# A change to a kernel

A Trainium2 kernel in raw Bass. Each change is traced through the code before it is run; then its result is given, and at the end why.

## The inputs

The reference program's inputs, by name, type and shape:

~~~text
x: float32 [16, 128, 256]
ctx_512: float32 [16, 128, 64]
L0_attn_conv_w: float32 [8192, 1, 4]
L0_attn_w_qkv: float32 [256, 8192]
L0_attn_w_z: float32 [256, 4096]
L0_attn_w_b: float32 [256, 32]
L0_attn_w_a: float32 [256, 32]
L0_attn_w_out: float32 [4096, 256]
L0_attn_dt_bias: float32 [32]
L0_attn_A_log: float32 [32]
L0_attn_norm_w: float32 [128]
L0_ffn_Wr: float32 [256, 7]
L0_ffn_br: float32 [7]
L0_ffn_gate_bias: float32 [7]
L0_ffn_Wup: float32 [7, 256, 256]
L0_ffn_bup: float32 [7, 256]
L0_ffn_Wgate: float32 [7, 256, 256]
L0_ffn_bgate: float32 [7, 256]
L0_ffn_Wdown: float32 [7, 256, 256]
L0_ffn_bdown: float32 [7, 256]
L0_ffn_Wsu: float32 [256, 256]
L0_ffn_bsu: float32 [256]
L0_ffn_Wsg: float32 [256, 256]
L0_ffn_bsg: float32 [256]
L0_ffn_Wsd: float32 [256, 256]
L0_ffn_bsd: float32 [256]
~~~

## The kernel

This version passes the check below. Parts that the changes do not touch are left out, as marked.

~~~python
import concourse.bass as bass
from concourse import mybir
from contextlib import ExitStack
B, S, H = 16, 128, 256
HV, HK = 32, 16
NSTEP = 4 * HK
LAG3, LAG4 = 8, 9
EARLY = 5
SLOTS = 9
RING = 12
NT = NSTEP + LAG4
NEG = -1.0e30
C_ONE, C_NW, C_M2, C_MQ, C_M1, C_PH, C_MH = 0, 1, 2, 3, 7, 9, 13
C_NK, C_R2, C_SK, C_NQ, C_SS, C_RR, C_XS = 24, 32, 144, 48, 96, 112, 128
C_DT, C_AL = 144, 176
W_KQ, W_V, W_Z = 0, 512, 1024
Q_BUP, Q_BGT, Q_WR, Q_BR, Q_GB, Q_W8, Q_MK = 0, 16, 32, 48, 56, 64, 72
Q_ST, Q_AG, Q_RS = 96, 192, 224
Q_MX, Q_RC, Q_XO = 256, 288, 320
Q_G, Q_BG, Q_F1, Q_F2, Q_T, Q_S, Q_P = 576, 608, 640, 672, 704, 736, 768
Q_ST2, Q_AG2, Q_RS2 = 832, 844, 848
XB, UB, SB = 4096, 16384, 17408
INV_OPS = 39
SEMS = """ld_x ld_small ld_kq ld_v ld_z ld_wo0 ld_wo1 ld_rows0 ld_rows1 ld_ctx ld_c st_rows st_out
st_x ld_xb st_t st_tn ld_tt ld_ta tn
cst idn xt_ps x_raw x_hi x_lo ba_ps ab pre sp gcum gt_ps
hi_kq lo_kq hi_v lo_v hi_z lo_z wo_scaled
kq_proj kq_tap3 kq_conv kq_silu sq norms nk r2 sk kq_mm kqs bp
dec dec_exp inv
ti_init zeros u1 u1_sb t64 t64_sb tt64 tt64_sb u2 u2_sb tt128 tt128_sb
z_mm z_silu v_proj v_tap3 v_conv v_silu v_tr vv d_mm delta o_mm og ss xs rr on on_tr on_T out_mm y_add
ln_s ln_a ln_v ln_pow x1 cc bias_tr bias_T ctx_rep x1_tr x1_T kb
score smax exp w_tr wt_act wt_dve pv att ln0 pow0 ln1 pow1
x2_tr x2_T gate_mm route route_exp p_tr p_T bias_mm y_bias
up u gate g_silu glu down y_exp""".split()
MIXED = ("s0 v5 s1 v6 ua0 v7 s2 s3 r2 ua1 s4 s5 ub0 s6 s7 ub1 r0 n ga0 ga1 r3 w0 w1 gb0 gb1 r1 w2 w3 r4 da0 w4 v0 "
# ... lines 37 to 58 left out
def decoder_layer(nc, x, ctx_kv, conv_w, w_qkv, w_z, w_b, w_a, w_out, dt_bias, a_log, norm_w,
# ... lines 60 to 63 left out
    ALU = mybir.AluOpType
    ACT = mybir.ActivationFunctionType
    AX = mybir.AxisListType
    st = ExitStack()
    with st:
        width = {}
        def sb(name, *dims):
            n = 1
            for d in dims:
                n *= d
            t = st.enter_context(nc.sbuf_tensor(name, [128, n], f32))
            width[name] = n
            return t
        def at(t, off, dims, p0=0, pn=128):
            w = width[t.name]
            return bass.AP(t, p0 * w + off, [[w, pn]] + [list(d) for d in dims])
        PS = [st.enter_context(nc.psum_tensor(f"ps{i}", [128, 512], f32)) for i in range(8)]
        for i in range(8):
            width[PS[i].name] = 512
        def ps(i, off=0, dims=((1, 512),), p0=0, pn=128):
            return at(PS[i], off, dims, p0, pn)
        sem = {k: st.enter_context(nc.semaphore("s_" + k)) for k in SEMS}
        sem_e = [st.enter_context(nc.semaphore(f"s_ld_e{e8}")) for e8 in range(8)]
        ld_rows = [sem["ld_rows0"], sem["ld_rows1"]]
        ld_wo = [sem["ld_wo0"], sem["ld_wo1"]]
        scratch = nc.dram_tensor("decay_rows", [HV, B, S], f32).ap()
        x_scr = nc.dram_tensor("x_blocks", [2, 4, 32, 32, 32], f32).ap()
        tt_scr = nc.dram_tensor("tt_blocks", [2, 4, 32, 32, 32], f32).ap()
        tn_scr = nc.dram_tensor("tn_blocks", [2, 4, 32, 32, 32], f32).ap()
        Y = sb("Y", B, H)
        BP = sb("BP", SLOTS, 8, 2, 128)
        TTF = sb("TTF", 8, 128)
        TA = sb("TA", 8, 64)
        U1 = sb("U1", 8, 32)
        U2 = sb("U2", 8, 64)
        WO = sb("WO", 2, 2, 256)
        EB = sb("EB", 2, 2, 4, 128)
        A1 = sb("A1", 2, 4, 128)
        A2 = sb("A2", 2, 4, 128)
        SQ = sb("SQ", 4, 2, 128)
        SZ = sb("SZ", 2, 4, 2, 128)
        DL = sb("DL", 8, 128)
        X = sb("X", 32, 32)
        TI = sb("TI", 32, 32)
        TM = sb("TM", 1024)
        UT = sb("UT", 256)
        HJ = sb("HJ", B, HV)
        CW = sb("CW", 64, 4)
        IDN = sb("IDN", 128)
        TRI = sb("TRI", 128)
        SM = sb("SM", 208)
        with ExitStack() as first:
            def sbr(name, n, dt=f32r):
                t = first.enter_context(nc.sbuf_tensor(name, [128, n], dt))
                width[name] = n
                return t
            XH, XL = sbr("XH", 4096), sbr("XL", 4096)
            WH, WL = sbr("WH", 1536), sbr("WL", 1536)
            WR = sbr("WR", 1536, f32)
            VV = sbr("VV", 1024, f32)
        KB = sb("KB", 32, 128)
        SC = sb("SC", 32, 128)
        WT = sb("WT", 32, 128)
        full = [[1, 1024]]
        idn = at(IDN, 0, [[1, 128]])
        one = at(SM, C_ONE, [[1, 1]])
        pr8 = range(8)
        def q(off, dims, p0=0, pn=128):
            return at(A1, off, dims, p0, pn)
        def kq_buf(n):
            return A2 if n < 6 and n % 2 else A1
        def z_half(m, i):
            return at(SZ, (m % 2) * 1024 + i * 512, [[1, 512]])
        def slot(n, off, dims, p0=0, pn=128):
            return at(BP, (n % SLOTS) * 2048 + off, dims, p0, pn)
        def y_row(b):
            return at(Y, b * 256, [[1, 256]])
        def x2_buf(g):
            return (A2, SZ)[g % 2]
        def u_buf(idx, off, dims):
            return at(BP, UB + off, dims) if idx % 2 == 0 else at(DL, off, dims)
        def s_buf(idx, off, dims):
            return at(SQ, off, dims) if idx % 2 == 0 else at(BP, SB + off, dims)
        def we(e8, part):
            return XB + e8 * 1536 + part * 512
        with nc.Block() as block:
            @block.sync
            def _(sp):
# ... lines 152 to 155 left out
                sp.dma_start(at(CW, 0, [[4, 64], [1, 4]]),
                             conv_w.rearrange("(t p) o k -> p t (o k)", p=128)).then_inc(sem["ld_small"], 16)
                sp.dma_start(at(SM, C_NW, [[1, 1]]), norm_w.rearrange("(p o) -> p o", o=1)).then_inc(sem["ld_small"], 16)
                sp.dma_start(at(SM, C_DT, [[1, 32]]),
                             dt_bias.rearrange("(o n) -> o n", o=1).broadcast_to([128, 32])).then_inc(sem["ld_small"], 16)
                sp.dma_start(at(SM, C_AL, [[1, 32]]),
                             a_log.rearrange("(o n) -> o n", o=1).broadcast_to([128, 32])).then_inc(sem["ld_small"], 16)
                def load_kq(hk):
                    if hk:
                        sp.wait_ge(sem["lo_kq"], hk)
                    for i, c in enumerate((HK * 128 + hk * 128, hk * 128)):
                        sp.dma_start(at(WR, W_KQ + i * 128, [[256, 2], [1, 128]]),
                                     w_qkv[:, c:c + 128].rearrange("(k p) n -> p k n", p=128)).then_inc(sem["ld_kq"], 16)
                def load_v(hk):
                    c = 2 * HK * 128 + 2 * hk * 128
                    if hk:
                        sp.wait_ge(sem["lo_v"], hk)
                    sp.dma_start(at(WR, W_V, [[256, 2], [1, 256]]),
                                 w_qkv[:, c:c + 256].rearrange("(k p) n -> p k n", p=128)).then_inc(sem["ld_v"], 16)
                def load_z(hk):
                    if hk:
                        sp.wait_ge(sem["lo_z"], hk)
                    else:
                        sp.wait_ge(sem["ba_ps"], 2)
                    sp.dma_start(at(WR, W_Z, [[256, 2], [1, 256]]),
                                 w_z[:, hk * 256:hk * 256 + 256].rearrange("(k p) n -> p k n", p=128)).then_inc(sem["ld_z"], 16)
                def load_wo(hk):
                    if hk >= 2:
                        sp.wait_ge(sem["out_mm"], 2 * (4 * (hk - 2) + 3) + 2)
                    sp.dma_start(at(WO, (hk % 2) * 512, [[256, 2], [1, 256]]),
                                 w_out[hk * 256:hk * 256 + 256, :].rearrange("(v p) n -> p v n", p=128)).then_inc(ld_wo[hk % 2], 16)
                def store_x(n):
                    j, g = divmod(n, 4)
                    sp.wait_ge(sem["bp"], 2 * n + 2)
                    if j >= 2:
                        sp.wait_ge(sem["ld_xb"], 16 * (j - 1))
                    for c in range(4):
                        sp.dma_start(x_scr[j % 2, c, 8 * g:8 * g + 8].rearrange("i s t -> s i t"),
                                     slot(n, 32 * c, [[256, 8], [1, 32]], 32 * c, 32)).then_inc(sem["st_x"], 16)
                def load_x(j):
                    sp.wait_ge(sem["st_x"], 256 * (j + 1))
                    if j:
                        sp.wait_ge(sem["inv"], INV_OPS * j)
                    sp.dma_start(at(X, 0, full), x_scr[j % 2].rearrange("c i s t -> (c i) (s t)")).then_inc(sem["ld_xb"], 16)
                def store_t(j):
                    sp.wait_ge(sem["inv"], INV_OPS * (j + 1))
                    if j >= 2:
                        sp.wait_ge(sem["ld_tt"], 256 * (j - 1))
                    sp.dma_start(tt_scr[j % 2].rearrange("c i s t -> (c i) (s t)"), at(TI, 0, full)).then_inc(sem["st_t"], 16)
                    sp.wait_ge(sem["tn"], j + 1)
                    if j >= 2:
                        sp.wait_ge(sem["ld_ta"], 192 * (j - 1))
                    sp.dma_start(tn_scr[j % 2].rearrange("c i s t -> (c i) (s t)"), at(TM, 0, full)).then_inc(sem["st_tn"], 16)
                def load_ta(m):
                    j, g = divmod(m, 4)
                    if g == 0:
                        sp.wait_ge(sem["st_tn"], 16 * (j + 1))
                    if m:
                        sp.wait_ge(sem["u2"], m)
                    for c, off in enumerate((0, 32, 0)):
                        sp.dma_start(at(TA, off, [[64, 8], [1, 32]], 32 * c, 32),
                                     tn_scr[j % 2, c, 8 * g:8 * g + 8].rearrange("i s t -> s i t")).then_inc(sem["ld_ta"], 16)
                def load_tt(m):
                    j, g = divmod(m, 4)
                    if g == 0:
                        sp.wait_ge(sem["st_t"], 16 * (j + 1))
                    if m:
                        sp.wait_ge(sem["d_mm"], 2 * m)
                    else:
                        sp.wait_ge(sem["zeros"], 1)
                    for c in range(4):
                        sp.dma_start(at(TTF, 32 * c, [[128, 8], [1, 32]], 32 * c, 32),
                                     tt_scr[j % 2, c, 8 * g:8 * g + 8].rearrange("i s t -> s i t")).then_inc(sem["ld_tt"], 16)
                def load_rows(n):
                    hk, g = divmod(n, 4)
                    if n >= 2:
                        sp.wait_ge(sem["bp"], 2 * (n - 2) + 2)
                    for v in range(2):
                        h = 2 * hk + v
                        sp.dma_start(at(EB, (n % 2) * 1024 + v * 512, [[1, 512]]),
                                     scratch[h:h + 1, 4 * g:4 * g + 4, :].rearrange("o b t -> o (b t)").broadcast_to([128, 512])
                                     ).then_inc(ld_rows[n % 2], 16)
# ... lines 238 to 277 left out
                        sp.wait_ge(sem["kq_mm"], 2 * NSTEP)
                        sp.wait_ge(sem["bp"], 2 * NSTEP)
# ... lines 280 to 302 left out
            def _(pool):
                cst = sem["cst"]
                def select(ap, pattern, base, cm, fill, op, then):
                    pool.wait_ge(cst, then - 1)
                    pool.affine_select(out=ap, in_=ap, compare_op=op, fill=fill, base=base, pattern=pattern,
                                       channel_multiplier=cm).then_inc(cst, 1)
                def split_lo(name, off, j):
                    pool.wait_ge(sem["hi_" + name], j + 1)
                    pool.tensor_tensor(at(WL, off, [[1, 512]]), at(WR, off, [[1, 512]]), at(WH, off, [[1, 512]]).bitcast(f32),
                                       ALU.subtract).then_inc(sem["lo_" + name], 1)
                def scale_wo(hk):
                    w = at(WO, (hk % 2) * 512, [[1, 512]])
                    pool.wait_ge(ld_wo[hk % 2], 16 * (hk // 2 + 1))
                    if hk == 0:
                        pool.wait_ge(sem["ld_small"], 96)
                    pool.tensor_scalar(w, w, at(SM, C_NW, [[1, 1]]), 1.0, ALU.mult, ALU.mult).then_inc(sem["wo_scaled"], 1)
                def decay(n):
                    hk, g = divmod(n, 4)
# ... lines 321 to 325 left out
                    pool.tensor_tensor(ap3, ap3, at(HJ, 4 * g * 32 + 2 * hk, [[1, 2], [32, 4], [0, 128]]),
                                       ALU.add).then_inc(sem["dec"], 1)
                    ap2 = at(EB, o, [[128, 8], [1, 128]])
                    pool.wait_ge(sem["dec"], 2 * n + 1)
                    pool.affine_select(out=ap2, in_=ap2, compare_op=ALU.is_ge, fill=NEG, base=0, pattern=[[0, 8], [1, 128]],
                                       channel_multiplier=-1).then_inc(sem["dec"], 1)
                def block_keys(b):
                    for hf in range(2):
                        pool.wait_ge(sem["x1_T"], 2 * b + 2)
                        if b:
                            pool.wait_ge(sem["score"], 8 * b)
                        else:
                            pool.wait_ge(sem["d_mm"], 2 * NSTEP)
                            pool.wait_ge(sem["cc"], 3)
                        pool.tensor_tensor(at(KB, hf * 2048, [[128, 16], [1, 128]]),
                                           at(X, 512 + (b % 2) * 256 + hf * 128, [[0, 16], [1, 128]]),
                                           q(Q_MK, [[1, 16], [0, 128]]), ALU.mult).then_inc(sem["kb"], 1)
                pool.memset(idn, 0.0).then_inc(cst, 1)
                select(idn, [[-1, 128]], 0, 1, 1.0, ALU.not_equal, 2)
                pool.memset(at(TRI, 0, [[1, 128]]), 1.0).then_inc(cst, 1)
                select(at(TRI, 0, [[1, 128]]), [[1, 128]], 0, -1, 0.0, ALU.is_ge, 4)
                pool.memset(one, 1.0).then_inc(cst, 1)
                pool.memset(at(SM, C_M2, [[1, 1]]), 1.0).then_inc(cst, 1)
                select(at(SM, C_M2, [[1, 1]]), [[0, 1]], -64, 1, 0.0, ALU.is_ge, 7)
                pool.memset(at(SM, C_PH, [[1, 4]]), 0.5).then_inc(cst, 1)
                pool.memset(at(SM, C_MH, [[1, 8]]), -0.5).then_inc(cst, 1)
                pool.wait_ge(cst, 9)
                split_lo("kq", W_KQ, 0)
                split_lo("v", W_V, 0)
                scale_wo(0)
                for n in range(NT):
# ... lines 357 to 359 left out
                    if n % 4 == 3 and n + 1 < NSTEP:
                        split_lo("kq", W_KQ, n // 4 + 1)
                    if s1:
                        buf = kq_buf(n)
                        pool.wait_ge(sem["kq_silu"], n + 1)
                        if n:
                            pool.wait_ge(sem["bp"], 2 * n)
                        pool.tensor_tensor(at(SQ, 0, full), at(buf, 0, full), at(buf, 0, full), ALU.mult).then_inc(sem["sq"], 1)
                        pool.wait_ge(sem["nk"], 2 * n + 1)
                        if n >= 8:
                            pool.wait_ge(sem["vv"], 4 * (n - 8) + 4)
                        pool.tensor_tensor(at(SM, C_SK + (n % 8) * 4, [[1, 4]]), at(SM, C_NK, [[1, 4]]),
                                           at(SM, C_PH, [[1, 4]]), ALU.pow).then_inc(sem["sk"], 1)
                    if sv and vn % 4 == 3 and vn + 1 < NSTEP:
                        split_lo("v", W_V, vn // 4 + 1)
# ... lines 375 to 385 left out
                    if s3:
                        xs, rr, szp = at(SM, C_XS, [[1, 8]]), at(SM, C_RR, [[1, 8]]), at(SZ, (m % 2) * 1024, [[128, 8], [1, 128]])
                        xs2 = at(SM, C_XS, [[2, 4], [1, 2]])
                        pool.wait_ge(sem["ss"], m + 1)
                        pool.tensor_scalar(xs, at(SM, C_SS, [[1, 8]]), 1.0 / 128, 1.0, ALU.mult, ALU.mult).then_inc(sem["xs"], 1)
                        pool.wait_ge(sem["xs"], 2 * m + 1)
                        pool.wait_ge(sem["nk"], 2 * m + 2)
                        pool.tensor_tensor(xs2, xs2, at(SM, C_NQ + (m % RING) * 4, [[1, 4], [0, 2]]), ALU.add).then_inc(sem["xs"], 1)
                        pool.wait_ge(sem["xs"], 2 * m + 2)
                        pool.tensor_tensor(rr, xs, at(SM, C_MH, [[1, 8]]), ALU.pow).then_inc(sem["rr"], 1)
                        pool.wait_ge(sem["rr"], m + 1)
                        pool.tensor_tensor(szp, szp, at(SM, C_RR, [[1, 8], [0, 128]]), ALU.mult).then_inc(sem["on"], 1)
                    if NSTEP - 4 <= k < NSTEP:
                        g = k % 4
# ... lines 400 to 402 left out
                    if m == NSTEP - 2:
                        mk = q(Q_MK, [[1, 16]])
                        pool.wait_ge(sem["bp"], 2 * NSTEP)
                        pool.memset(at(EB, 8, [[9, 128]]), 1.0)
                        pool.wait_ge(sem["kq_mm"], 2 * NSTEP)
                        pool.memset(mk, 1.0).then_inc(sem["cc"], 1)
                        pool.wait_ge(sem["cc"], 1)
# ... lines 410 to 421 left out
                for kind, a, i in mixed_steps():
# ... lines 423 to 428 left out
                    elif kind == "f":
                        for b in range(4 * a, 4 * a + 4):
                            rs = q(Q_RS2 + 50 + b % 4, [[1, 1]])
                            pool.wait_ge(sem["ln1"], 4 * b + 3)
                            pool.tensor_tensor(rs, rs, at(SM, C_MH, [[1, 1]]), ALU.pow).then_inc(sem["pow1"], 1)
            @block.scalar
            def _(act):
                def split_hi(name, off, j):
                    act.wait_ge(sem["ld_" + name], (32 if name == "kq" else 16) * (j + 1))
                    if j and name == "kq":
                        act.wait_ge(sem["kq_proj"], 8 * j)
                    if j and name == "v":
                        act.wait_ge(sem["v_proj"], 8 * j)
                    if j and name == "z":
                        act.wait_ge(sem["z_mm"], 8 * j)
                    act.activation(at(WH, off, [[1, 512]]), at(WR, off, [[1, 512]]), ACT.Copy).then_inc(sem["hi_" + name], 1)
                def kq_tap3(n):
                    back = n - 2 if n < 6 else n - 1
                    if back >= 0:
                        act.wait_ge(sem["kq_mm"], 2 * back + 2)
                    if n == 0:
                        act.wait_ge(sem["ld_small"], 96)
                    for i, tile in enumerate((HK + n // 4, n // 4)):
                        act.wait_ge(sem["kq_proj"], 2 * n + 1 + i)
                        act.activation(at(kq_buf(n), i * 512, [[1, 512]]), ps(i), ACT.Copy,
                                       scale=at(CW, tile * 4 + 3, [[1, 1]])).then_inc(sem["kq_tap3"], 1)
                def decay_exp(n):
                    act.wait_ge(sem["dec"], 2 * n + 2)
                    act.activation(at(EB, (n % 2) * 1024, full), at(EB, (n % 2) * 1024, full), ACT.Exp).then_inc(sem["dec_exp"], 1)
                def x1_T(b):
                    act.wait_ge(sem["x1_tr"], b + 1)
                    if b >= 2:
                        act.wait_ge(sem["score"], 8 * (b - 1))
                    if b == 0:
                        act.wait_ge(sem["inv"], INV_OPS * HK)
                    act.activation(at(X, (b % 2) * 256, [[1, 256]]), ps(4, 0, [[1, 256]]), ACT.Copy,
                                   scale=8.0 ** -0.5).then_inc(sem["x1_T"], 1)
                    if b >= 2:
                        act.wait_ge(sem["kb"], 2 * (b - 1))
                    act.activation(at(X, 512 + (b % 2) * 256, [[1, 256]]), ps(4, 256, [[1, 256]]), ACT.Copy).then_inc(sem["x1_T"], 1)
# ... lines 469 to 494 left out
                        act.wait_ge(sem["kq_conv"], 6 * n + 6)
                        act.activation(at(kq_buf(n), 0, full), at(kq_buf(n), 0, full), ACT.Silu).then_inc(sem["kq_silu"], 1)
# ... lines 497 to 501 left out
                                       ACT.Copy).then_inc(sem["t64_sb"], 1)
# ... lines 503 to 517 left out
                        act.wait_ge(sem["r2"], n + 1)
                        for b in range(4):
                            act.wait_ge(sem["kq_mm"], 2 * n + 1 + b // 2)
                            act.activation(at(SQ, b * 256, [[1, 256]]), ps(2 + b // 2, (b % 2) * 256, [[1, 256]]), ACT.Copy,
                                           scale=at(SM, C_R2 + b, [[1, 1]])).then_inc(sem["kqs"], 1)
# ... lines 523 to 548 left out
                        act.wait_ge(sem["sk"], vn + 1)
# ... lines 550 to 616 left out
            def _(dve):
                def tap(name, n, buf, tiles, s):
                    for i, tile in enumerate(tiles):
                        acc = at(buf, i * 512 + s, [[128, 4], [1, 128 - s]])
                        if s == 1:
                            dve.wait_ge(sem[name + "_tap3"], 2 * n + 1 + i)
                        else:
                            dve.wait_ge(sem[name + "_conv"], 6 * n + 2 * (s - 2) + i + 1)
                        dve.scalar_tensor_tensor(acc, ps(i, 0, [[128, 4], [1, 128 - s]]), at(CW, tile * 4 + 3 - s, [[1, 1]]), acc,
                                                 ALU.mult, ALU.add).then_inc(sem[name + "_conv"], 1)
                def kq_tap(n, s):
                    tap("kq", n, kq_buf(n), (HK + n // 4, n // 4), s)
                def v_tap(n, s):
                    tap("v", n, A2, (32 + 2 * (n // 4), 33 + 2 * (n // 4)), s)
# ... lines 631 to 700 left out
                def pump(count):
                    while count and under_way:
                        said = next(under_way[0], "over")
                        if said == "over":
                            under_way.pop(0)
                        else:
                            count -= 1
# ... lines 708 to 710 left out
                        dve.wait_ge(sem["kq_mm"], 2 * NSTEP)
# ... lines 712 to 721 left out
                def apply_x1(g):
                    dve.wait_ge(sem["ln_pow"], g + 1)
                    for b in range(4 * g, 4 * g + 4):
                        dve.tensor_scalar(y_row(b), y_row(b), q(Q_AG + 2 * b, [[1, 1]]), q(Q_RS + b, [[1, 1]]),
                                          ALU.subtract, ALU.mult).then_inc(sem["x1"], 1)
                def norm_rows(b, stats, aggr, rs, ln, power):
                    dve.bn_stats(q(stats, [[1, 6]]), y_row(b)).then_inc(ln, 1)
                    dve.wait_ge(ln, 4 * b + 1)
                    dve.bn_aggr(q(aggr, [[1, 2]]), q(stats, [[1, 6]])).then_inc(ln, 1)
                    dve.wait_ge(ln, 4 * b + 2)
                    dve.tensor_scalar(q(rs, [[1, 1]]), q(aggr + 1, [[1, 1]]), 1e-5, None, ALU.add).then_inc(ln, 1)
                    dve.wait_ge(power, b + 1)
                    dve.tensor_scalar(y_row(b), y_row(b), q(aggr, [[1, 1]]), q(rs, [[1, 1]]), ALU.subtract,
                                      ALU.mult).then_inc(ln, 1)
# ... lines 736 to 748 left out
                for half in range(2):
                    dve.wait_ge(sem["ba_ps"], half + 1)
                    dve.tensor_scalar(at(SZ, half * 512, [[64, 8], [1, 32]]), ps(half, 0, [[64, 8], [1, 32]]), -1.0, None,
                                      ALU.mult).then_inc(sem["ab"], 1)
                    dve.tensor_tensor(at(SZ, half * 512 + 32, [[64, 8], [1, 32]]), ps(half, 32, [[64, 8], [1, 32]]),
                                      at(SM, C_DT, [[0, 8], [1, 32]]), ALU.add).then_inc(sem["ab"], 1)
                pre, spl = sem["pre"], sem["sp"]
                tm, az, lnx, tiny = at(TM, 0, full), at(SZ, 1024, full), at(X, 0, full), at(DL, 0, full)
                dve.wait_ge(pre, 2)
                dve.tensor_scalar(tm, az, 1.0, None, ALU.add).then_inc(spl, 1)
                dve.wait_ge(pre, 4)
                dve.tensor_scalar(tm, tm, -1.0, None, ALU.add).then_inc(spl, 1)
                dve.wait_ge(spl, 2)
                dve.tensor_scalar(tiny, tm, 0.0, None, ALU.is_equal).then_inc(spl, 1)
                dve.wait_ge(spl, 3)
                dve.tensor_tensor(tm, tm, tiny, ALU.add).then_inc(spl, 1)
                dve.tensor_tensor(lnx, lnx, tiny, ALU.add).then_inc(spl, 1)
                dve.wait_ge(spl, 4)
                dve.reciprocal(tm, tm).then_inc(spl, 1)
                dve.wait_ge(spl, 5)
                dve.tensor_tensor(az, az, lnx, ALU.mult).then_inc(spl, 1)
                dve.wait_ge(spl, 7)
                dve.tensor_tensor(az, az, tm, ALU.mult).then_inc(spl, 1)
                dve.wait_ge(spl, 8)
                dve.scalar_tensor_tensor(at(SZ, 0, full), at(SZ, 0, full), 0.0, az, ALU.max, ALU.add).then_inc(spl, 1)
                dve.wait_ge(spl, 9)
                dve.scalar_tensor_tensor(at(TM, 0, [[32, 16], [1, 32]]), at(SZ, 32, [[64, 16], [1, 32]]), -1.0,
                                         at(SM, C_AL, [[0, 16], [1, 32]]), ALU.mult, ALU.mult).then_inc(spl, 1)
                dve.wait_ge(sem["gcum"], 1)
                dve.tensor_copy(at(TM, 512, [[1, 512]]), ps(2)).then_inc(spl, 1)
                dve.wait_ge(spl, 11)
                dve.scalar_tensor_tensor(at(HJ, 0, [[32, 16], [1, 32]]), at(TM, 512, [[32, 16], [1, 32]]), -1.0,
                                         at(SZ, 0, [[64, 16], [1, 32]]), ALU.mult, ALU.subtract).then_inc(spl, 1)
                dve.wait_ge(sem["gt_ps"], 1)
                dve.tensor_copy(at(X, 0, [[1, 512]]), ps(3)).then_inc(spl, 1)
                kq_tap(0, 1)
                for n in range(NT):
# ... lines 786 to 792 left out
                    if s3:
                        dve.wait_ge(sem["u1"], m + 1)
                        for i in range(2):
                            dve.tensor_scalar(at(U1, 0, [[1, 256]], 32 + 64 * i, 32), ps(6 + i, 0, [[1, 256]], 32 + 64 * i, 32),
                                              -1.0, None, ALU.mult).then_inc(sem["u1_sb"], 1)
                    if s1:
                        if n > EARLY or n == 0:
                            kq_tap(n, 3)
                            pump(rate)
                        if n < EARLY:
                            for s in (1, 2, 3):
                                kq_tap(n + 1, s)
                                pump(rate)
                    pump(3 * rate)
                    if s3:
                        dve.wait_ge(sem["tt64"], m + 1)
                        for i in range(2):
                            dve.tensor_copy(at(TTF, 32 + 64 * i, [[128, 8], [1, 32]], 64 * i, 32),
                                            ps(6 + i, 0, [[32, 8], [1, 32]], 64 * i, 32)).then_inc(sem["tt64_sb"], 1)
                    if n % 4 == 3:
                        pump(1000)
# ... lines 814 to 816 left out
                    if s3:
                        if k > NSTEP - 4:
                            apply_x1(k % 4 - 1)
                    if sv:
                        v_tap(vn, 1)
                        pump(rate)
                    if s1:
                        dve.wait_ge(sem["norms"], n + 1)
                        if n:
                            dve.wait_ge(sem["sk"], n)
                        dve.tensor_scalar(at(SM, C_NK, [[1, 4]]), ps(6, 0, [[1, 4]]), 1e-6, None, ALU.add).then_inc(sem["nk"], 1)
                        dve.tensor_scalar(at(SM, C_NQ + (n % RING) * 4, [[1, 4]]), ps(6, 4, [[1, 4]]), 1e-6, 128e-6, ALU.add,
                                          ALU.mult).then_inc(sem["nk"], 1)
                        dve.wait_ge(sem["nk"], 2 * n + 1)
                        if n:
                            dve.wait_ge(sem["kqs"], 4 * n)
                        dve.reciprocal(at(SM, C_R2, [[1, 4]]), at(SM, C_NK, [[1, 4]])).then_inc(sem["r2"], 1)
                    if sv:
                        v_tap(vn, 2)
                        pump(rate)
                    pump(rate)
                    if s3:
                        dve.wait_ge(sem["tt128"], m + 1)
                        dve.tensor_copy(at(TTF, 64, [[128, 8], [1, 64]], 0, 64),
                                        ps(6, 0, [[64, 8], [1, 64]], 0, 64)).then_inc(sem["tt128_sb"], 1)
                    if sv:
                        v_tap(vn, 3)
                        pump(rate)
                    if s1:
                        dve.wait_ge(sem["kqs"], 4 * n + 4)
                        dve.wait_ge(sem["dec_exp"], n + 1)
                        if n >= SLOTS:
                            dve.wait_ge(sem["o_mm"], 2 * (n - SLOTS) + 2)
                        for v in range(2):
                            dve.tensor_tensor(slot(n, v * 256, [[512, 4], [128, 2], [1, 128]]),
                                              at(SQ, 0, [[256, 4], [128, 2], [1, 128]]),
                                              at(EB, (n % 2) * 1024 + v * 512, [[128, 4], [0, 2], [1, 128]]),
                                              ALU.mult).then_inc(sem["bp"], 1)
                    if k == NSTEP - 1:
                        apply_x1(2)
                    if s4:
                        for i in range(2):
                            yo = at(Y, (4 * (k % 4) + 2 * i) * 256, [[1, 512]])
                            dve.wait_ge(sem["out_mm"], 2 * k + 1 + i)
                            if k >= 4:
                                dve.wait_ge(sem["y_add"], 2 * (k - 4) + 1 + i)
                            dve.tensor_tensor(yo, yo, ps(7 - i), ALU.add).then_inc(sem["y_add"], 1)
                            pump(2 * rate)
                    if s3:
                        dve.wait_ge(sem["z_silu"], 2 * m + 2)
                        for i in range(2):
                            dve.wait_ge(sem["o_mm"], 2 * m + 1 + i)
                            dve.tensor_tensor(z_half(m, i), z_half(m, i), ps(6 + i), ALU.mult).then_inc(sem["og"], 1)
                    if EARLY <= n and n + 1 < NSTEP:
                        kq_tap(n + 1, 1)
# ... lines 872 to 881 left out
                def r(off):
                    return q(off, [[8, 4], [1, 7]])
                def rb(off):
                    return q(off, [[1, 4], [0, 7]])
                def top(f, c):
# ... lines 887 to 890 left out
                    dve.wait_ge(rt, c + 2)
                    dve.tensor_tensor(r(Q_T), r(Q_T), q(Q_W8, [[0, 4], [1, 7]]), ALU.mult).then_inc(rt, 1)
                    dve.wait_ge(rt, c + 3)
                    dve.tensor_reduce(q(Q_S, [[1, 4]]), r(Q_T), AX.X, ALU.max).then_inc(rt, 1)
# ... lines 895 to 898 left out
                for kind, a, i in mixed_steps():
# ... lines 900 to 941 left out
                    elif kind == "r2":
# ... lines 943 to 947 left out
                        dve.wait_ge(rt, c + 2)
                        dve.tensor_tensor(r(Q_P + 32 * (a % 2)), r(Q_T), rb(Q_S), ALU.mult).then_inc(rt, 1)
                    elif kind == "r4":
                        for j in range(2):
                            yo = at(Y, (4 * a + 2 * j) * 256, [[1, 512]])
                            dve.wait_ge(sem["bias_mm"], 2 * a + j + 1)
                            dve.wait_ge(sem["x2_T"], 2 * a + 2)
                            dve.tensor_tensor(yo, yo, ps(2 + j), ALU.add).then_inc(sem["y_bias"], 1)
                    elif kind == "g":
                        s_ap = s_buf(a, i * 512, [[1, 512]])
                        dve.wait_ge(sem["g_silu"], 2 * a + i + 1)
                        dve.tensor_tensor(s_ap, s_ap, u_buf(a, i * 512, [[1, 512]]), ALU.mult).then_inc(sem["glu"], 1)
                    elif kind == "d":
                        g, e8 = divmod(a, 8)
# ... lines 962 to 965 left out
                        for b in range(2):
# ... lines 967 to 969 left out
                            dve.scalar_tensor_tensor(yo, ps(i, b * 256, [[1, 256]]),
                                                     q(Q_P + 32 * (g % 2) + 8 * (2 * i + b) + e8, [[1, 1]]), yo, ALU.mult,
                                                     ALU.add).then_inc(sem["y_exp"], 1)
                    elif kind == "f":
                        for b in range(4 * a, 4 * a + 4):
# ... lines 975 to 977 left out
            def _(pe):
                def three(out, sa, sb_, ma, mb, kt):
                    pe.matmul(out, sa, ma, start=(kt == 0), stop=False)
                    pe.matmul(out, sa, mb, start=False, stop=False)
                    return pe.matmul(out, sb_, ma, start=False, stop=(kt == 1))
                def proj(bank, off, g):
                    for kt in range(2):
                        w, xo = off + kt * 256, kt * 2048 + g * 512
                        t = three(ps(bank), at(WH, w, [[1, 128]]), at(WL, w, [[1, 128]]), at(XH, xo, [[1, 512]]),
                                  at(XL, xo, [[1, 512]]), kt)
                    return t
                def kq_proj(n):
                    if n >= NSTEP:
                        return
                    if n % 4 == 0:
                        pe.wait_ge(sem["lo_kq"], n // 4 + 1)
                    vn = n - 1 - LAG3 + 1
                    for i in range(2):
                        if vn >= 0:
                            pe.wait_ge(sem["v_conv"], 6 * vn + 5 + i)
                        elif n:
                            pe.wait_ge(sem["kq_conv"], 6 * (n - 1) + 5 + i)
                        else:
                            pe.wait_ge(sem["ab"], 2 * i + 2)
                            pe.wait_ge(sem["x_lo"], 8)
                        proj(i, W_KQ + 128 * i, n % 4).then_inc(sem["kq_proj"], 1)
                def x1_tr(b):
                    pe.wait_ge(sem["x1"], b + 1)
                    if b >= 2:
                        pe.wait_ge(sem["att"], 3 * (b - 2) + 2)
                    elif b:
                        pe.wait_ge(sem["on_T"], 2 * NSTEP - 1)
                    else:
                        pe.wait_ge(sem["delta"], 2 * NSTEP - 1)
                    for kt in range(2):
                        pe.transpose(ps(4, kt * 128, [[1, 128]]), at(Y, b * 256 + kt * 128, [[1, 128]]), idn)
                    if b == 0:
                        pe.wait_ge(sem["ctx_rep"], 4)
                    for hf in range(2):
                        t = pe.transpose(ps(4, 256 + hf * 128, [[1, 128]]), at(BP, b * 256 + hf * 128, [[1, 128]]), idn)
                    t.then_inc(sem["x1_tr"], 1)
# ... lines 1019 to 1035 left out
                pe.wait_ge(sem["cst"], 9)
                pe.matmul(ps(2), at(TRI, 0, [[1, 128]]), at(TM, 0, [[1, 512]]), start=True, stop=True).then_inc(sem["gcum"], 1)
                pe.wait_ge(sem["sp"], 11)
                for c in range(4):
# ... lines 1040 to 1042 left out
                for n in range(NT):
# ... lines 1044 to 1046 left out
                    if s3:
                        hk, g = divmod(m, 4)
                        pe.wait_ge(sem["ld_ta"], 48 * (m + 1))
                        for i in range(2):
                            if m:
                                pe.wait_ge(sem["og"], 2 * m - 1 + i)
                            else:
                                pe.wait_ge(sem["nk"], 2 * (n - 1) + 2)
                            r0 = 64 * i
                            for pr in pr8:
                                t = pe.matmul(ps(6 + i, pr * 32, [[1, 32]], r0 + 32, 32), slot(m, pr * 256 + r0 + 32, [[1, 32]], r0, 32),
                                              at(TA, pr * 64, [[1, 32]], r0, 32), start=True, stop=True)
                        t.then_inc(sem["u1"], 1)
                        if g == 0:
# ... lines 1061 to 1063 left out
                            for b in range(2):
                                for kt in range(2):
                                    xo, w = kt * 2048 + (4 * g + 2 * i + b) * 128, W_Z + kt * 256
                                    t = three(ps(4 + i, b * 256, [[1, 256]]), at(XH, xo, [[1, 128]]), at(XL, xo, [[1, 128]]),
                                              at(WH, w, [[1, 256]]), at(WL, w, [[1, 256]]), kt)
                            t.then_inc(sem["z_mm"], 1)
                    if n < EARLY:
                        kq_proj(n + 1)
                    if s3:
                        pe.wait_ge(sem["ld_tt"], 64 * (m + 1))
                        pe.wait_ge(sem["u1_sb"], 2 * m + 2)
                        for pr in pr8:
                            t = pe.matmul(ps(6, 256 + pr * 32, [[1, 32]], 32, 32), at(TTF, pr * 128 + 32, [[1, 32]], 32, 32),
                                          at(U1, pr * 32, [[1, 32]], 32, 32), start=True, stop=True)
                        t.then_inc(sem["t64"], 1)
                        for i in range(2):
                            r0 = 32 + 64 * i
                            for pr in pr8:
                                t = pe.matmul(ps(6 + i, pr * 32, [[1, 32]], 64 * i, 32), at(U1, pr * 32, [[1, 32]], r0, 32),
                                              at(TTF, pr * 128 + r0, [[1, 32]], r0, 32), start=True, stop=True)
                        t.then_inc(sem["tt64"], 1)
                    if sv:
                        if vn % 4 == 0:
                            pe.wait_ge(sem["lo_v"], vn // 4 + 1)
                        for i in range(2):
                            if s1:
                                pe.wait_ge(sem["kq_conv"], 6 * n + 5 + i)
                            else:
                                pe.wait_ge(sem["v_conv"], 6 * (vn - 1) + 5 + i)
                            proj(i, W_V + 128 * i, vn % 4).then_inc(sem["v_proj"], 1)
                    if s3:
                        pe.wait_ge(sem["t64_sb"], m + 1)
                        pe.wait_ge(sem["tt64_sb"], 2 * m + 2)
                        for pr in pr8:
                            t = pe.matmul(ps(7, pr * 64, [[1, 64]], 64, 64), slot(m, pr * 256 + 64, [[1, 64]], 0, 64),
                                          at(TA, pr * 64, [[1, 64]], 0, 64), start=True, stop=True)
                        t.then_inc(sem["u2"], 1)
                    if s1:
                        buf = kq_buf(n)
                        pe.wait_ge(sem["sq"], n + 1)
                        if s3:
                            pe.wait_ge(sem["t64_sb"], m + 1)
                            pe.wait_ge(sem["tt64_sb"], 2 * m + 2)
                        elif n:
                            pe.wait_ge(sem["nk"], 2 * n)
                        for i in range(2):
                            for b in range(4):
                                t = pe.matmul(ps(6, i * 4 + b, [[1, 1]]), at(SQ, i * 512 + b * 128, [[1, 128]]), one, start=True, stop=True)
                        t.then_inc(sem["norms"], 1)
                        for b in range(4):
                            if n and b % 2 == 0:
                                pe.wait_ge(sem["kqs"], 4 * (n - 1) + 2 + b)
                            t = pe.matmul(ps(2 + b // 2, (b % 2) * 256, [[1, 256]]), at(buf, b * 128, [[1, 128]]),
                                          at(buf, b * 128, [[512, 2], [1, 128]]), start=True, stop=True)
                            if b % 2:
                                t.then_inc(sem["kq_mm"], 1)
                    if s3:
                        pe.wait_ge(sem["u2_sb"], m + 1)
                        if s1:
                            pe.wait_ge(sem["nk"], 2 * n + 2)
                        for pr in pr8:
                            t = pe.matmul(ps(6, pr * 64, [[1, 64]], 0, 64), at(U2, pr * 64, [[1, 64]], 64, 64),
                                          at(TTF, pr * 128 + 64, [[1, 64]], 64, 64), start=True, stop=True)
                        t.then_inc(sem["tt128"], 1)
                    if s4:
                        pe.wait_ge(sem["on"], k + 1)
# ... lines 1130 to 1192 left out
                        pe.wait_ge(sem["kqs"], 4 * NSTEP)
# ... lines 1194 to 1198 left out
                        2: (sem["kqs"], 4 * NSTEP - 2), 3: (sem["bias_T"], 1)}
# ... lines 1200 to 1304 left out
_INS = ['x', 'ctx_512', 'L0_attn_conv_w', 'L0_attn_w_qkv', 'L0_attn_w_z', 'L0_attn_w_b', 'L0_attn_w_a',
# ... lines 1306 to 1308 left out
def kernel(**inputs):
# ... lines 1310 to 1315 left out
    for name in _INS:
        a = _np.ascontiguousarray(inputs[name])
        arrays[f"in_{name}_dram"] = a
        args.append(nc.dram_tensor(f"in_{name}_dram", a.shape, _mybir.dt.from_np(a.dtype), kind="ExternalInput").ap())
    args.append(nc.dram_tensor("out_0_dram", (16, 128, 256), _mybir.dt.float32, kind="ExternalOutput").ap())
# ... lines 1321 to 1324 left out
~~~

## The check

Each version is built for the chip and then run in the instruction-level simulator with its race detector on. The run must end, and the outputs must be finite and agree with the reference within bounds. A version can fail by a data race, a semaphore race, a deadlock, NaN or inf, wrong values, a read of memory that it has not written, or a refusal by the build. The simulator fills memory that was never written with NaN and refuses most reads of bytes that still belong to an earlier tile.

## Change 1, to the kernel above

~~~diff
--- before.py
+++ after.py
@@ -11,7 +11,7 @@
 NT = NSTEP + LAG4
 NEG = -1.0e30
 C_ONE, C_NW, C_M2, C_MQ, C_M1, C_PH, C_MH = 0, 1, 2, 3, 7, 9, 13
-C_NK, C_R2, C_SK, C_NQ, C_SS, C_RR, C_XS = 24, 32, 144, 48, 96, 112, 128
+C_DG, C_NK, C_R2, C_SK, C_NQ, C_SS, C_RR, C_XS = 184, 24, 32, 144, 48, 96, 112, 128
 C_DT, C_AL = 144, 176
 W_KQ, W_V, W_Z = 0, 512, 1024
 Q_BUP, Q_BGT, Q_WR, Q_BR, Q_GB, Q_W8, Q_MK = 0, 16, 32, 48, 56, 64, 72
@@ -25,7 +25,7 @@
 st_x ld_xb st_t st_tn ld_tt ld_ta tn
 cst idn xt_ps x_raw x_hi x_lo ba_ps ab pre sp gcum gt_ps
 hi_kq lo_kq hi_v lo_v hi_z lo_z wo_scaled
-kq_proj kq_tap3 kq_conv kq_silu sq norms nk r2 sk kq_mm kqs bp
+kq_proj kq_tap3 kq_conv kq_silu sq nq_mm nq dg nk r2 sk kq_mm kqs bp
 dec dec_exp inv
 ti_init zeros u1 u1_sb t64 t64_sb tt64 tt64_sb u2 u2_sb tt128 tt128_sb
 z_mm z_silu v_proj v_tap3 v_conv v_silu v_tr vv d_mm delta o_mm og ss xs rr on on_tr on_T out_mm y_add
@@ -101,6 +101,7 @@
         A1 = sb("A1", 2, 4, 128)
         A2 = sb("A2", 2, 4, 128)
         SQ = sb("SQ", 4, 2, 128)
+        Q2 = sb("Q2", 4, 128)
         SZ = sb("SZ", 2, 4, 2, 128)
         DL = sb("DL", 8, 128)
         X = sb("X", 32, 32)
@@ -363,9 +364,10 @@
                         buf = kq_buf(n)
                         pool.wait_ge(sem["kq_silu"], n + 1)
                         if n:
-                            pool.wait_ge(sem["bp"], 2 * n)
-                        pool.tensor_tensor(at(SQ, 0, full), at(buf, 0, full), at(buf, 0, full), ALU.mult).then_inc(sem["sq"], 1)
-                        pool.wait_ge(sem["nk"], 2 * n + 1)
+                            pool.wait_ge(sem["nq_mm"], n)
+                        qh = at(buf, 512, [[1, 512]])
+                        pool.tensor_tensor(at(Q2, 0, [[1, 512]]), qh, qh, ALU.mult).then_inc(sem["sq"], 1)
+                        pool.wait_ge(sem["nk"], n + 1)
                         if n >= 8:
                             pool.wait_ge(sem["vv"], 4 * (n - 8) + 4)
                         pool.tensor_tensor(at(SM, C_SK + (n % 8) * 4, [[1, 4]]), at(SM, C_NK, [[1, 4]]),
@@ -389,7 +391,7 @@
                         pool.wait_ge(sem["ss"], m + 1)
                         pool.tensor_scalar(xs, at(SM, C_SS, [[1, 8]]), 1.0 / 128, 1.0, ALU.mult, ALU.mult).then_inc(sem["xs"], 1)
                         pool.wait_ge(sem["xs"], 2 * m + 1)
-                        pool.wait_ge(sem["nk"], 2 * m + 2)
+                        pool.wait_ge(sem["nq"], m + 1)
                         pool.tensor_tensor(xs2, xs2, at(SM, C_NQ + (m % RING) * 4, [[1, 4], [0, 2]]), ALU.add).then_inc(sem["xs"], 1)
                         pool.wait_ge(sem["xs"], 2 * m + 2)
                         pool.tensor_tensor(rr, xs, at(SM, C_MH, [[1, 8]]), ALU.pow).then_inc(sem["rr"], 1)
@@ -803,6 +805,10 @@
                             for s in (1, 2, 3):
                                 kq_tap(n + 1, s)
                                 pump(rate)
+                    if 1 <= n <= NSTEP:
+                        dve.wait_ge(sem["nq_mm"], n)
+                        dve.tensor_scalar(at(SM, C_NQ + ((n - 1) % RING) * 4, [[1, 4]]), ps(7, 256, [[1, 4]]), 1e-6, 128e-6, ALU.add,
+                                          ALU.mult).then_inc(sem["nq"], 1)
                     pump(3 * rate)
                     if s3:
                         dve.wait_ge(sem["tt64"], m + 1)
@@ -820,21 +826,24 @@
                     if sv:
                         v_tap(vn, 1)
                         pump(rate)
-                    if s1:
-                        dve.wait_ge(sem["norms"], n + 1)
-                        if n:
-                            dve.wait_ge(sem["sk"], n)
-                        dve.tensor_scalar(at(SM, C_NK, [[1, 4]]), ps(6, 0, [[1, 4]]), 1e-6, None, ALU.add).then_inc(sem["nk"], 1)
-                        dve.tensor_scalar(at(SM, C_NQ + (n % RING) * 4, [[1, 4]]), ps(6, 4, [[1, 4]]), 1e-6, 128e-6, ALU.add,
-                                          ALU.mult).then_inc(sem["nk"], 1)
-                        dve.wait_ge(sem["nk"], 2 * n + 1)
-                        if n:
-                            dve.wait_ge(sem["kqs"], 4 * n)
-                        dve.reciprocal(at(SM, C_R2, [[1, 4]]), at(SM, C_NK, [[1, 4]])).then_inc(sem["r2"], 1)
                     if sv:
                         v_tap(vn, 2)
                         pump(rate)
                     pump(rate)
+                    if s1:
+                        for b in range(4):
+                            if b % 2 == 0:
+                                dve.wait_ge(sem["kq_mm"], 2 * n + 1 + b // 2)
+                            dve.scalar_tensor_tensor(at(SQ, b * 256, [[1, 128]]), ps(2 + b // 2, (b % 2) * 256, [[1, 128]]), 1.0, idn,
+                                                     ALU.mult, ALU.mult, accum_out=at(SM, C_DG + b, [[1, 1]])).then_inc(sem["dg"], 1)
+                        dve.wait_ge(sem["dg"], 4 * n + 4)
+                        if n:
+                            dve.wait_ge(sem["sk"], n)
+                        dve.tensor_scalar(at(SM, C_NK, [[1, 4]]), at(SM, C_DG, [[1, 4]]), 1e-6, None, ALU.add).then_inc(sem["nk"], 1)
+                        dve.wait_ge(sem["nk"], n + 1)
+                        if n:
+                            dve.wait_ge(sem["kqs"], 4 * n)
+                        dve.reciprocal(at(SM, C_R2, [[1, 4]]), at(SM, C_NK, [[1, 4]])).then_inc(sem["r2"], 1)
                     if s3:
                         dve.wait_ge(sem["tt128"], m + 1)
                         dve.tensor_copy(at(TTF, 64, [[128, 8], [1, 64]], 0, 64),
@@ -1001,6 +1010,11 @@
                             pe.wait_ge(sem["ab"], 2 * i + 2)
                             pe.wait_ge(sem["x_lo"], 8)
                         proj(i, W_KQ + 128 * i, n % 4).then_inc(sem["kq_proj"], 1)
+                def q_norms(n):
+                    pe.wait_ge(sem["sq"], n + 1)
+                    for b in range(4):
+                        t = pe.matmul(ps(7, 256 + b, [[1, 1]]), at(Q2, b * 128, [[1, 128]]), one, start=True, stop=True)
+                    t.then_inc(sem["nq_mm"], 1)
                 def x1_tr(b):
                     pe.wait_ge(sem["x1"], b + 1)
                     if b >= 2:
@@ -1051,7 +1065,7 @@
                             if m:
                                 pe.wait_ge(sem["og"], 2 * m - 1 + i)
                             else:
-                                pe.wait_ge(sem["nk"], 2 * (n - 1) + 2)
+                                pe.wait_ge(sem["nq"], n - 1)
                             r0 = 64 * i
                             for pr in pr8:
                                 t = pe.matmul(ps(6 + i, pr * 32, [[1, 32]], r0 + 32, 32), slot(m, pr * 256 + r0 + 32, [[1, 32]], r0, 32),
@@ -1067,6 +1081,12 @@
                                     t = three(ps(4 + i, b * 256, [[1, 256]]), at(XH, xo, [[1, 128]]), at(XL, xo, [[1, 128]]),
                                               at(WH, w, [[1, 256]]), at(WL, w, [[1, 256]]), kt)
                             t.then_inc(sem["z_mm"], 1)
+                            if i == 0 and n <= NSTEP:
+                                pe.wait_ge(sem["u1_sb"], 2 * m + 2)
+                                q_norms(n - 1)
+                    elif 1 <= n <= NSTEP:
+                        pe.wait_ge(sem["nq"], n - 1)
+                        q_norms(n - 1)
                     if n < EARLY:
                         kq_proj(n + 1)
                     if s3:
@@ -1076,6 +1096,8 @@
                             t = pe.matmul(ps(6, 256 + pr * 32, [[1, 32]], 32, 32), at(TTF, pr * 128 + 32, [[1, 32]], 32, 32),
                                           at(U1, pr * 32, [[1, 32]], 32, 32), start=True, stop=True)
                         t.then_inc(sem["t64"], 1)
+                        if n <= NSTEP:
+                            pe.wait_ge(sem["nq"], n)
                         for i in range(2):
                             r0 = 32 + 64 * i
                             for pr in pr8:
@@ -1100,16 +1122,7 @@
                         t.then_inc(sem["u2"], 1)
                     if s1:
                         buf = kq_buf(n)
-                        pe.wait_ge(sem["sq"], n + 1)
-                        if s3:
-                            pe.wait_ge(sem["t64_sb"], m + 1)
-                            pe.wait_ge(sem["tt64_sb"], 2 * m + 2)
-                        elif n:
-                            pe.wait_ge(sem["nk"], 2 * n)
-                        for i in range(2):
-                            for b in range(4):
-                                t = pe.matmul(ps(6, i * 4 + b, [[1, 1]]), at(SQ, i * 512 + b * 128, [[1, 128]]), one, start=True, stop=True)
-                        t.then_inc(sem["norms"], 1)
+                        pe.wait_ge(sem["kq_silu"], n + 1)
                         for b in range(4):
                             if n and b % 2 == 0:
                                 pe.wait_ge(sem["kqs"], 4 * (n - 1) + 2 + b)
@@ -1119,8 +1132,6 @@
                                 t.then_inc(sem["kq_mm"], 1)
                     if s3:
                         pe.wait_ge(sem["u2_sb"], m + 1)
-                        if s1:
-                            pe.wait_ge(sem["nk"], 2 * n + 2)
                         for pr in pr8:
                             t = pe.matmul(ps(6, pr * 64, [[1, 64]], 0, 64), at(U2, pr * 64, [[1, 64]], 64, 64),
                                           at(TTF, pr * 128 + 64, [[1, 64]], 64, 64), start=True, stop=True)
~~~

### Trace

1. Hunks in order.
- `C_DG = 184` adds SM columns 184..187.
- SEMS drops `norms` and adds `nq_mm`, `nq`, `dg`. `nk` now rises once per n, not twice.
- `Q2` is new, 512 fp32 per partition.
- Pool: the square covers only the q half (`buf` 512..1023) into Q2 and waits `nq_mm` n. The `sk` step waits `nk` n+1.
- Pool s3: the wait becomes `nq` m+1.
- DVE: C_NQ for n-1 is formed one trip later from `ps(7, 256)`.
- DVE: C_NK comes from four diagonal reductions of banks 2/3, with junk output into SQ.
- PE: `q_norms` writes bank 7, columns 256..259. `u1`, `tt64`, the k/q product and `tt128` have changed waits.

2. Does Q2 fit?
- Lasting tensors in fp32: Y 4096, BP 18432, TTF 1024, TA 512, U1 256, U2 512, WO 1024, EB 2048, A1+A2+SQ 3072, SZ 2048, DL+X+TI+TM 4096, UT 256, HJ 512, CW 256, IDN+TRI 256, SM 208. Sum 38608.
- The `first` group is 8192 + 4608 + 1024 = 13824, more than KB+SC+WT at 12288. Total 52432, or 209728 bytes.
- Q2 adds 2048, giving 211776. The Trainium skill's SBUF page gives about 208 KiB usable. About 1 KiB remains. There are two more semaphores in net.

3. Does C_DG damage anything? C_AL covers 176..207, so 184..187 lie in it. The printed reader of C_AL is the pre-loop DVE op before `dve.wait_ge(sem["gcum"], 1)`, and PE issues gcum after its input TM, which that op writes. SM is 208 wide. C_SK ends at 175. No clash.

4. Is the diagonal the k norm? For b the stationary is `at(buf, b*128)` and the moving is k_b then q_b, so columns (b%2)*256..+127 of bank 2+b//2 hold K^T K. Times IDN and summed, row i gives |k_i|², which old `ps(6, 0+b)` held. The q half matches old `ps(6, 4+b)`. Operands: one PSUM input, one SBUF input, fp32 output, so the one-PSUM-input rule is kept. IDN is finished by `cst` 9, which PE waits for before gcum, and DVE waits for gcum. The Vector page speaks of an accumulator output, but the Trainium skill does not say that this op's accumulator adds; a residual risk.

5. Are the DVE reads ordered? n=0: `kq_mm` ≥1 covers bank 2, ≥2 covers bank 3. PE may write bank 3 while DVE reads bank 2, different banks. `dg` 4n+4 precedes the C_NK op; `nk` n+1 precedes reciprocal. ScalarE reads banks 2/3 only after `r2` n+1. PE refills them after `kqs` 4(n-1)+2+b, which sits behind r2, hence behind dg. Ordered.

6. SQ: the junk write at n follows the bp(n-1) reads on DVE itself. The former pool wait on `bp` 2n is gone. Can the write overtake the read? There are waits between them, on `kq_mm` 2n+1 and others. ScalarE's kqs(n-1) writes were awaited by `kqs` 4n at bp(n-1). kqs(n) follows r2(n). No fault is seen.

7. Bank 7, early trips. n=1: PE waits `nq` 0 and `sq` 1, issues q_norms(0), `nq_mm`=1. DVE waits 1, writes C_NQ slot 0, `nq`=1. n=2: PE waits `nq` 1 before overwriting. n=8, m=0: u1 waits `nq` 7, which is the read made at trip 7. Closed.

8. Bank 7, steady trips. n=20, m=12: u1 waits `og` 23 then 24, so the old o product is consumed. DVE copies U1 giving `u1_sb` 26; q_norms(19) waits 26, so DVE is not reading the bank. t64 goes to bank 6. tt64 into banks 6/7 waits `nq` 20, so columns 256..259 are read before it and before u2, which covers columns 0..511 on partitions 64..127. `start=True` there finds no open accumulation group. n=64: m=56, q_norms(63), `nq`=64, and the pool at m=63 waits 64. n=65 on: no q_norms and no nq wait.

9. Deadlock? PE at n waits `sq` n, from pool trip n-1, ahead of that trip's nk wait. Pool's square at n waits `nq_mm` n, issued early in PE trip n. kq_mm(n) waits for `kq_silu` n+1, not for `sq` n+1. DVE at n needs `nq_mm` n after its u1 copy, which q_norms awaits. Taps for n+1 with n<EARLY need kq_proj(n+1), issued after q_norms(n-1), which does not need them. DVE's diagonals need kq_mm(n), behind DVE work that comes ahead of them, such as earlier taps, `u1_sb`, `nq` n and `tt64_sb`. No cycle in the printed lines.

10. Removed coverage: kq_mm formerly came after `sq` n+1, so `kq_tap3`'s wait on kq_mm also protected the square's read of `buf`. Now kq_mm waits for `kq_silu` n+1 in its place. Who guards A1?
- kq_tap3(2) at trip 1 rewrites A1 of n=0: it waits for kq_proj(2), which PE issues after q_norms(0) waited `sq` 1. Closed, and likewise up to kq_tap3(6), which replaces A1 of n=4.
- kq_tap3(7) rewrites A1 of n=6. Its waits are `kq_mm` 14 and `kq_proj`; kq_proj(7) waits `kq_conv`, none holding `sq` 7. q_norms(6) comes only in trip 7.
- Another path: pool square(6), then pool's decay(7), `dec` 16, ScalarE's decay_exp(7), then kq_tap3(7) in ScalarE order. It closes if decay(n+1) follows the square and decay_exp(n+1) precedes the tap. The call positions are left out in both engines.

11. That pool-side path also matters in time: the square waits `kq_silu` 7 and `nq_mm` 6, while the tap waits for the whole product. A detector judging order would still need the decay link. It stays open, not shown broken.

12. NQ ring: slot j%12 is written at trip j+1; its former value, for j-12, is read by pool at trip j-4. Five trips apart, with the `on`, output and og chains between. Q2: pool's rewrite at n waits `nq_mm` n, so q_norms(n-1) has read it. Any unseen line keyed to the old `nk` count is not visible.

13. Weighing: the bank 7 sharing closes by `nq` n, `u1_sb` 2m+2 and `og`. The riskiest new access is pool's read of A1's q half against kq_tap3(n+1) for n≥6, closed only if the dec / dec_exp chain stands between. The likely first failure, if any, is a data race there; the accumulator's operation is the second risk. On the printed lines the forecast is a pass, with moderate confidence.

Verdict before the run: it passes the check (chance of passing: 69 in 100).

### Result

The version passed the check. It also gave the right result on a Trainium2 chip.

## Why change 1 passed

A near version deadlocked:

~~~text
DeadlockException: Deadlock detected!
simulate(): machine quiescent with 6 timeline(s) still parked — deadlock:
  Core 0: PE is stuck at I-28352 (EventSemaphore, just before kernel.py:1016): s_nq (Sem145) is 64 and must be >= 71. Everything found on this core that adds to it has run; DVE I-14112 (TensorScalarPtr, kernel.py:810) is the last in program order.
  Core 0: DVE is stuck at I-14481 (EventSemaphore, just before kernel.py:872): s_out_mm (Sem186) is 126 and must be >= 127. PE I-28373 (Matmult, kernel.py:1163) would add 1, but comes 18 instructions after I-28352, where PE is stuck; 1 more instruction would add to it.
[cut]
~~~

From that version to this one:

~~~diff
--- before.py
+++ after.py
@@ -1085,5 +1085,5 @@
                                 pe.wait_ge(sem["u1_sb"], 2 * m + 2)
                                 q_norms(n - 1)
-                    elif 1 <= n:
+                    elif 1 <= n <= NSTEP:
                         pe.wait_ge(sem["nq"], n - 1)
                         q_norms(n - 1)
~~~

The easiest place to break is the tail. DVE adds to `nq` only under `if 1 <= n <= NSTEP`, so it ends at 64. With NT = 73, trips run to n = 72. PE skips the new `q_norms` call, and the `u1_sb` wait before it, in trips 65 to 71 through `if i == 0 and n <= NSTEP` (these trips take the `s3` branch). At n = 72, m would be 64, `s3` is over, and `elif 1 <= n <= NSTEP` skips `pe.wait_ge(sem["nq"], n - 1)`.

The near version has `elif 1 <= n:`. At n = 72 PE then waits for `nq` 71 while it stands at 64, exactly the message. DVE waits for `out_mm` 127 = 2*63+1, which PE would give later in that same trip (k = 63), so both park.

Within the steady trips bank 7 is shared safely. `u1` follows `og`, `q_norms` follows `u1_sb` 2m+2, and `tt64` follows `nq` n, so DVE has read columns 256 to 259 before PE writes on. The deciding rule, that a wait needs an increment that some trip really issues, comes from the code and the message.

The trace in hindsight. The forecast was right. Step 8 decided it: it orders the bank 7 users and says "n=65 on: no q_norms and no nq wait", which is true. It quotes neither guard, though, and does not visit n = 72, where the `elif` bound matters; step 9 tests no tail trip either. The sums of step 2 recount to 211776 bytes, with about 1 KiB left. Steps 10, 11 and 13 rest on left-out positions of decay and decay_exp; the race-checked run reported no race on A1, without showing which link orders it. The pass and the right chip result settle step 4's doubt that `accum_out` adds the diagonal.

To carry over. When work is moved one trip later in a software-pipelined loop, run the last trips by hand in every branch and compare each wait's count with the final total of its increments, here `nq` 64 against n - 1 = 71 at n = 72.
